# A change to a kernel

A Trainium2 kernel in Tile for eight cores. Each change is traced through the code before it is run; then its result is given, and at the end why.

## The inputs

From the reference program:

~~~python
kernel_name = 'mk_seq_preln_d2_jaxref_r4_ba83b3'
~~~

The reference program's inputs, by name, type and shape, before any split over the cores:

~~~text
L0_attn_x: bfloat16 [8, 512, 256]
L0_attn_Wq: bfloat16 [256, 256]
L0_attn_Aq: bfloat16 [256, 8]
L0_attn_Bq: bfloat16 [8, 256]
L0_attn_Wk: bfloat16 [256, 256]
L0_attn_Ak: bfloat16 [256, 8]
L0_attn_Bk: bfloat16 [8, 256]
L0_attn_Wv: bfloat16 [256, 256]
L0_attn_Av: bfloat16 [256, 8]
L0_attn_Bv: bfloat16 [8, 256]
L0_attn_Wp: bfloat16 [256, 256]
L0_ffn_gate_w: bfloat16 [8, 256]
L0_ffn_gate_bank: bfloat16 [8, 256, 512]
L0_ffn_up_bank: bfloat16 [8, 256, 512]
L0_ffn_down_bank: bfloat16 [8, 512, 256]
L1_attn_W_in: bfloat16 [3072, 256]
L1_attn_b_in: bfloat16 [3072]
L1_attn_W_out: bfloat16 [256, 1024]
L1_attn_b_out: bfloat16 [256]
L1_ffn_w_gate: bfloat16 [704, 256]
L1_ffn_w_up: bfloat16 [704, 256]
L1_ffn_w_down: bfloat16 [256, 704]
~~~

## The kernel

This version passes the check below.

~~~python
import numpy as np
from concourse import mybir
F32 = mybir.dt.float32
BF16 = mybir.dt.bfloat16
AF = mybir.ActivationFunctionType
ALU = mybir.AluOpType
AX = mybir.AxisListType
T = 512
NT = 4
D = 256
GR = 128
NG = 11
NSLOT = GR * NG
ALL8 = ("core_a", "core_b", "hbm")
def input_shard_spec():
    return {
        "L0_attn_x": (ALL8, None, None),
        "L1_attn_W_in": (ALL8, None),
        "L1_attn_W_out": (None, ALL8),
        "L1_ffn_w_gate": (ALL8, None),
        "L1_ffn_w_up": (ALL8, None),
        "L1_ffn_w_down": (ALL8, None),
    }
def _bf16_split(v, n):
    import ml_dtypes
    parts, rest = [], np.asarray(v, np.float64)
    for _ in range(n):
        p = rest.astype(np.float32).astype(ml_dtypes.bfloat16)
        parts.append(p)
        rest = rest - p.astype(np.float64)
    return parts
def _consts():
    import ml_dtypes
    bf = ml_dtypes.bfloat16
    start = 2.0 ** (-(2.0 ** (-(np.log2(16) - 3))))
    slopes = np.array([start * start**i for i in range(16)])
    kaug = np.zeros((128, 4, T), bf)
    qaug = np.zeros((128, 1), np.float32)
    j = np.arange(T)
    for h in range(16):
        g, p = divmod(h, 4)
        parts = _bf16_split(-slopes[h] * j, 3)
        for r in range(3):
            kaug[32 * p + 16 + r, g, :] = parts[r]
    for p in range(4):
        qaug[32 * p + 16 : 32 * p + 19, 0] = 1.0
    f = np.arange(32, dtype=np.float32) / 31.0
    theta = (10000.0**f).astype(np.float32)
    pos = np.arange(T, dtype=np.float32)[None, :] / theta[:, None]
    cos = np.tile(np.cos(pos), (4, 1)).astype(bf)
    sn = np.sin(pos)
    sin = np.concatenate([sn, -sn, sn, -sn], 0).astype(bf)
    ident = np.eye(128).astype(bf)
    mask = (np.arange(128)[None, :] >= np.arange(128)[:, None]).astype(bf)
    tri = (np.arange(128)[None, :] > np.arange(128)[:, None]).astype(bf)
    identf = np.eye(128).astype(np.float32)
    iota = np.tile(np.arange(NSLOT, dtype=np.uint16)[None, :], (128, 1))
    pidx = (np.arange(128)[:, None] + 128 * np.arange(NG)[None, :]).astype(np.float32)
    low = np.zeros((8, 8), np.float32)
    low[np.arange(8)[:, None] > np.arange(8)[None, :]] = 1.0
    sml = np.zeros((128, 8 + 64 + 16), np.float32)
    sml[:, 0:8] = np.arange(8, 0, -1)
    sml[:, 8:72] = low.reshape(1, 64)
    sml[:, 72:88] = np.arange(16)
    return dict(tri=tri, identf=identf, iota=iota, pidx=pidx, sml=sml, kaug=kaug, qaug=qaug, cos=cos, sin=sin, ident=ident, mask=mask)
def kernel(tc, ins, outs):
    import contextlib
    from concourse import bass
    nc = tc.nc
    out = outs[0]
    C = {k: nc.inline_tensor(v, name="cst_" + k) for k, v in _consts().items()}
    with contextlib.ExitStack() as es:
        P1 = es.enter_context(tc.sbuf_pool(name="p1", bufs=1))
        W2 = es.enter_context(tc.sbuf_pool(name="w2", bufs=2))
        W4 = es.enter_context(tc.sbuf_pool(name="w4", bufs=5))
        PB = es.enter_context(tc.psum_pool(name="pb", bufs=2))
        PS = es.enter_context(tc.psum_pool(name="ps", bufs=4))
        p0cm = tc.sbuf_pool(name="p0", bufs=1)
        P0 = p0cm.__enter__()
        def big(dt=F32, n=1024):
            return PB.tile([128, n], dt, name="pbig", tag="pbig")
        def small(shape=(128, 512), dt=F32):
            return PS.tile(list(shape), dt, name="psm", tag="psm")
        def cload(name, shape, dt, eng, pool=P1):
            t = pool.tile(shape, dt, name="c_" + name)
            eng.dma_start(out=t[:], in_=C[name][:])
            return t
        def sync_dep(a, b):
            tc.add_manual_dep(a.ins, b.ins.name, mybir.DependencyInfo(mybir.DependencyClass.Sync, mybir.DependencyReason.DATA), reason="order")
        xb = P0.tile([128, NT, D], BF16, name="xb")
        nc.sync.dma_start(out=xb[:], in_=ins["L0_attn_x"][0].rearrange("(t p) d -> p t d", p=128))
        ident = cload("ident", [128, 128], BF16, nc.scalar)
        wnat, anat, bnat = {}, {}, {}
        for n, eng in (("q", nc.sync), ("k", nc.scalar), ("v", nc.gpsimd)):
            wnat[n] = P0.tile([128, 2, D], BF16, name="wnat" + n)
            eng.dma_start(out=wnat[n][:], in_=ins["L0_attn_W" + n][:, :].rearrange("(c p) d -> p c d", p=128))
            anat[n] = P0.tile([128, 2, 8], BF16, name="anat" + n)
            eng.dma_start(out=anat[n][:], in_=ins["L0_attn_A" + n][:, :].rearrange("(c p) r -> p c r", p=128))
            bnat[n] = P0.tile([8, D], BF16, name="bnat" + n)
            eng.dma_start(out=bnat[n][:], in_=ins["L0_attn_B" + n][:, :])
        qaug = cload("qaug", [128, 1], F32, nc.sync)
        kaug = cload("kaug", [128, 4, T], BF16, nc.scalar, P0)
        mask = cload("mask", [128, 128], BF16, nc.sync)
        wp = P0.tile([128, 2, D], BF16, name="wp")
        nc.gpsimd.dma_start(out=wp[:], in_=ins["L0_attn_Wp"][:, :].rearrange("(c p) d -> p c d", p=128))
        gw = P0.tile([8, D], BF16, name="gw")
        nc.gpsimd.dma_start(out=gw[:], in_=ins["L0_ffn_gate_w"][:, :])
        win_s = P0.tile([128, 3, D], BF16, name="win_s")
        nc.gpsimd.dma_start(out=win_s[:], in_=ins["L1_attn_W_in"][:, :].rearrange("(c p) d -> p c d", p=128))
        wo_s = P0.tile([128, 2, 128], BF16, name="wo_s")
        nc.gpsimd.dma_start(out=wo_s[:], in_=ins["L1_attn_W_out"][:, :].rearrange("(c p) d -> p c d", p=128))
        NF = 512 + 704
        fw = P0.tile([88, NF], BF16, name="fw")
        nc.gpsimd.memset(fw[:, 512:1216], 1.0)
        nc.gpsimd.dma_start(out=fw[:, 0:256], in_=ins["L1_ffn_w_gate"][:, :])
        nc.gpsimd.dma_start(out=fw[:, 256:512], in_=ins["L1_ffn_w_up"][:, :])
        nc.gpsimd.dma_start(out=fw[0:32, 512:1216], in_=ins["L1_ffn_w_down"][:, :])
        tri = cload("tri", [128, 128], BF16, nc.sync)
        identf = cload("identf", [128, 128], F32, nc.sync, P0)
        iota = cload("iota", [128, NSLOT], mybir.dt.uint16, nc.sync, P0)
        pidx = cload("pidx", [128, NG], F32, nc.sync)
        sml = cload("sml", [128, 88], F32, nc.sync)
        cosT = cload("cos", [128, T], BF16, nc.sync)
        sinT = cload("sin", [128, T], BF16, nc.sync)
        brow = P1.tile([1, 2048], BF16, name="brow")
        nc.sync.dma_start(out=brow[:], in_=ins["L1_attn_b_in"][0:2048].unsqueeze(0))
        bv = P1.tile([128, 1024], BF16, name="bv")
        nc.sync.dma_start(out=bv[:], in_=ins["L1_attn_b_in"][2048:3072].unsqueeze(0).broadcast_to([128, 1024]))
        bo = P1.tile([128, D], BF16, name="bo")
        nc.sync.dma_start(out=bo[:], in_=ins["L1_attn_b_out"][:].unsqueeze(0).broadcast_to([128, D]))
        mhalf = P1.tile([128, 1], F32, name="mhalf")
        nc.vector.memset(mhalf[:], -0.5)
        ones = P1.tile([128, 128], BF16, name="ones")
        nc.vector.memset(ones[:], 1.0)
        gball = P1.tile([128, 8, 2, 512], BF16, name="gball", tag="m0")
        uball = P1.tile([128, 8, 2, 512], BF16, name="uball", tag="m1")
        dball = P1.tile([128, 8, 4, D], BF16, name="dball", tag="m2")
        x = P1.tile([128, NT, D], F32, name="x")
        nc.vector.tensor_copy(out=x[:], in_=xb[:])
        def ln_tile(t):
            st = W2.tile([128, 6], F32, name="st")
            mv = W2.tile([128, 2], F32, name="mv")
            nc.vector.bn_stats(out=st[:], in_=x[:, t, :])
            nc.vector.bn_aggr(out=mv[:], in_=st[:])
            rs = W2.tile([128, 1], F32, name="rs")
            nc.vector.tensor_scalar_add(rs[:], mv[:, 1:2], 1e-5)
            rstd = W2.tile([128, 1], F32, name="rstd")
            nc.gpsimd.tensor_tensor(out=rstd[:], in0=rs[:], in1=mhalf[:], op=ALU.pow)
            return mv, rstd
        def normalize(dst, t):
            mv, rstd = ln_tile(t)
            return nc.vector.tensor_scalar(out=dst, in0=x[:, t, :], scalar1=mv[:, 0:1], scalar2=rstd[:, 0:1], op0=ALU.subtract, op1=ALU.mult)
        def transposed(dst, src, eng):
            pt = small((128, 2, 128), BF16)
            for c in range(2):
                nc.tensor.transpose(pt[:, c, :], src[:, c * 128 : c * 128 + 128], ident[:])
            if eng is nc.scalar:
                return nc.scalar.copy(out=dst, in_=pt[:])
            return eng.tensor_copy(out=dst, in_=pt[:])
        xn = P0.tile([128, NT, D], BF16, name="xn", tag="xn")
        xT0 = P0.tile([128, 2, T], BF16, name="xT", tag="xT")
        for t in range(NT):
            normalize(xn[:, t, :], t)
            last = transposed(xT0[:, :, t * 128 : t * 128 + 128], xn[:, t, :], nc.scalar)
        wqk = {}
        for n in "qk":
            wqk[n] = P0.tile([128, 2, 16, 32], BF16, name="wT" + n)
            nc.gpsimd.memset(wqk[n][:], 0.0)
        wvT = P0.tile([128, 2, D], BF16, name="wTv")
        for n in "qkv":
            aT = P0.tile([8, D], BF16, name="aT" + n)
            pa = small((8, D), BF16)
            for c in range(2):
                nc.tensor.transpose(pa[:, c * 128 : (c + 1) * 128], anat[n][:, c, :], ident[:])
            nc.vector.tensor_scalar_mul(aT[:], pa[:], 2.0)
            pw = small((128, 2, D))
            for kc in range(2):
                for oc in range(2):
                    nc.tensor.matmul(pw[:, kc, oc * 128 : oc * 128 + 128], lhsT=wnat[n][:, oc, kc * 128 : kc * 128 + 128], rhs=ident[:], start=True, stop=False)
                    nc.tensor.matmul(pw[:, kc, oc * 128 : oc * 128 + 128], lhsT=bnat[n][:, kc * 128 : kc * 128 + 128], rhs=aT[:, oc * 128 : oc * 128 + 128], start=False, stop=True)
            if n == "v":
                nc.vector.tensor_copy(out=wvT[:], in_=pw[:])
            else:
                for kc in range(2):
                    nc.vector.tensor_copy(out=wqk[n][:, kc, :, 0:16], in_=pw[:, kc, :].rearrange("p (h e) -> p h e", e=16))
        wpT = P0.tile([128, 2, D], BF16, name="wpT")
        pp = small((128, 2, D), BF16)
        for g in range(2):
            for c in range(2):
                nc.tensor.transpose(pp[:, g, c * 128 : c * 128 + 128], wp[:, c, g * 128 : g * 128 + 128], ident[:])
        nc.vector.tensor_copy(out=wpT[:], in_=pp[:])
        gwT = P1.tile([128, 2, 8], BF16, name="gwT")
        pg = small((128, 2, 8), BF16)
        for c in range(2):
            nc.tensor.transpose(pg[:, c, :], gw[:, c * 128 : c * 128 + 128], ident[0:8, 0:8])
        nc.vector.tensor_copy(out=gwT[:], in_=pg[:])
        for e in range(0, 8, 2):
            for d_, nm in ((gball, "gate"), (uball, "up"), (dball, "down")):
                i_ = nc.sync.dma_start(out=d_[:, e : e + 2], in_=ins["L0_ffn_%s_bank" % nm][e : e + 2].rearrange("e (c p) h -> p e c h", p=128))
                sync_dep(i_, last)
        NPAIR = (4, 2, 1, 1)
        def attn_tile(t, score, pv, scale, mask_eng, prio=None):
            w = (t + 1) * 128
            for u in range(8 // NPAIR[t]):
                prs = range(u * NPAIR[t], (u + 1) * NPAIR[t])
                ps = big()
                for pi, pr in enumerate(prs):
                    for kb in range(t + 1):
                        for i in range(2):
                            o = i * 512 + pi * w + kb * 128
                            score(ps[:, o : o + 128], i, pr, kb)
                pt = W4.tile([128, 2, 512], BF16, name="pt", tag="pt")
                tot = NPAIR[t] * w
                nc.scalar.activation(out=pt[:, :, 0:tot], in_=ps[:].rearrange("p (i n) -> p i n", i=2)[:, :, 0:tot], func=AF.Exp, scale=scale)
                dg = pt[:, :, 0:tot].rearrange("p i (a n) -> p i a n", n=w)[:, :, :, t * 128 : w]
                mb = mask[:].unsqueeze(1).unsqueeze(1).broadcast_to([128, 2, NPAIR[t], 128])
                mask_eng.tensor_tensor(out=dg, in0=dg, in1=mb, op=ALU.mult)
                for pi, pr in enumerate(prs):
                    for i in range(2):
                        pv(pr, i, [(kb, pt[:, i, pi * w + kb * 128 : pi * w + kb * 128 + 128]) for kb in range(t + 1)])
        qT = P0.tile([128, 4, T], BF16, name="qT")
        kT = P0.tile([128, 4, T], BF16, name="kT")
        for g in range(4):
            pq = small()
            for kc in range(2):
                nc.tensor.matmul(pq[:], lhsT=wqk["q"][:, kc, 4 * g : 4 * g + 4, :].rearrange("p h e -> p (h e)"), rhs=xT0[:, kc, :], start=kc == 0, stop=kc == 1)
            nc.scalar.activation(out=qT[:, g, :], in_=pq[:], func=AF.Identity, bias=qaug[:, 0:1], scale=0.25)
            pk = small()
            for kc in range(2):
                nc.tensor.matmul(pk[:], lhsT=wqk["k"][:, kc, 4 * g : 4 * g + 4, :].rearrange("p h e -> p (h e)"), rhs=xT0[:, kc, :], start=kc == 0, stop=kc == 1)
            nc.vector.tensor_tensor(out=kT[:, g, :], in0=pk[:], in1=kaug[:, g, :], op=ALU.add)
        va = P0.tile([128, NT, 16, 17], BF16, name="va")
        nc.gpsimd.memset(va[:], 1.0)
        for t in range(NT):
            pv_ = small((128, D))
            for kc in range(2):
                nc.tensor.matmul(pv_[:], lhsT=xT0[:, kc, t * 128 : t * 128 + 128], rhs=wvT[:, kc, :], start=kc == 0, stop=kc == 1)
            nc.vector.tensor_copy(out=va[:, t, :, 0:16], in_=pv_[:].rearrange("p (h e) -> p h e", e=16))
        pay_a = [P0.tile([128, 384], BF16, name="pay_a%d" % kc) for kc in range(2)]
        pay_o = P0.tile([128, D], BF16, name="pay_o")
        pay_g = P0.tile([128, 2, 2, 88], BF16, name="pay_g")
        pay_d = P0.tile([88, 8, 32], BF16, name="pay_d")
        ev_a = [P1.tile([128, 8, 384], BF16, name="ev_a%d" % kc) for kc in range(2)]
        ev_o = P1.tile([128, 8, D], BF16, name="ev_o")
        ev_g = P1.tile([128, 8, 2, 2, 88], BF16, name="ev_g")
        ev_d = P1.tile([88, 8, 8, 32], BF16, name="ev_d")
        def quant(dst, src, parts, ncol, pool, tag, meng):
            nb = ncol // 16
            blk = lambda a: a.rearrange("p (b e) -> p b e", e=16)
            sc = pool.tile([parts, nb], F32, name="qsc", tag=tag + "sc")
            nc.vector.tensor_reduce(out=sc[:], in_=blk(src), axis=AX.X, op=ALU.max, apply_absolute_value=True)
            nc.vector.tensor_scalar(out=sc[:], in0=sc[:], scalar1=1.0 / 6.0, scalar2=1e-12, op0=ALU.mult, op1=ALU.max)
            ri = pool.tile([parts, nb], F32, name="qri", tag=tag + "ri")
            nc.vector.reciprocal(ri[:], sc[:])
            nc.vector.tensor_scalar(out=ri[:], in0=ri[:], scalar1=1.0 - 2.0**-22, scalar2=None, op0=ALU.mult)
            xs = pool.tile([parts, ncol], F32, name="qx", tag=tag + "x")
            meng.tensor_tensor(out=blk(xs[:]), in0=blk(src), in1=ri[:].unsqueeze(2).broadcast_to([parts, nb, 16]), op=ALU.mult)
            cc = pool.tile([parts, ncol], F32, name="qc", tag=tag + "c")
            nc.scalar.activation(out=cc[:], in_=xs[:], func=AF.Abs, scale=float(2**22))
            xr = pool.tile([parts, ncol], F32, name="qr", tag=tag + "r")
            nc.vector.scalar_tensor_tensor(out=xr[:], in0=cc[:], scalar=float(2**22), in1=xs[:], op0=ALU.max, op1=ALU.add)
            nc.vector.scalar_tensor_tensor(out=xs[:], in0=cc[:], scalar=float(2**22), in1=xr[:], op0=ALU.max, op1=ALU.subtract, reverse1=True)
            meng.tensor_tensor(out=blk(dst), in0=blk(xs[:]), in1=sc[:].unsqueeze(2).broadcast_to([parts, nb, 16]), op=ALU.mult)
        def prep_attn_weights():
            for kc in range(2):
                pw = small((128, 384), BF16)
                for c in range(3):
                    nc.tensor.transpose(pw[:, c * 128 : c * 128 + 128], win_s[:, c, kc * 128 : kc * 128 + 128], ident[:])
                nc.vector.tensor_copy(out=pay_a[kc][:], in_=pw[:])
            pw = small((128, D), BF16)
            for c in range(2):
                nc.tensor.transpose(pw[:, c * 128 : c * 128 + 128], wo_s[:, c, :], ident[:])
            nc.vector.tensor_copy(out=pay_o[:], in_=pw[:])
            with tc.collective(replica_groups=[list(range(8))], shared_outs=[ev_a[0][:], ev_a[1][:], ev_o[:]], sems=1) as cc:
                (recv,) = cc.sems
                for dst, src in ((ev_a[0][:], pay_a[0][:]), (ev_a[1][:], pay_a[1][:]), (ev_o[:], pay_o[:])):
                    cc.remote_dma_broadcast_einops(dst, src, remote_sem=recv, repeat="R p f -> S p R f")
                cc.wait_inc(recv, 48, acquire=[ev_a[0][:], ev_a[1][:], ev_o[:]])
        def prep_ffn_weights():
            fq = P0.tile([88, NF], BF16, name="fq")
            quant(fq[:], fw[:], 88, NF, P0, "wq", nc.gpsimd)
            pw = small((128, 4, 88), BF16)
            for m in range(2):
                for kc in range(2):
                    nc.tensor.transpose(pw[:, 2 * m + kc, :], fq[:, m * 256 + kc * 128 : m * 256 + kc * 128 + 128], ident[0:88, 0:88])
            nc.vector.tensor_copy(out=pay_g[:].rearrange("p m c f -> p (m c) f"), in_=pw[:])
            pw = small((88, 8, 32), BF16)
            for c in range(8):
                nc.tensor.transpose(pw[:, c, :], fq[0:32, 512 + c * 88 : 512 + c * 88 + 88], ident[0:32, 0:32])
            nc.vector.tensor_copy(out=pay_d[:], in_=pw[:])
            with tc.collective(replica_groups=[list(range(8))], shared_outs=[ev_g[:], ev_d[:]], sems=1) as cc:
                (recv,) = cc.sems
                fl = lambda t, s: t[:].rearrange(s)
                cc.remote_dma_broadcast_einops(fl(ev_g, "p r m c f -> p r (m c f)"), fl(pay_g, "p m c f -> p (m c f)"), remote_sem=recv, repeat="R p f -> S p R f")
                cc.remote_dma_broadcast_einops(fl(ev_d, "p r m c -> p r (m c)"), fl(pay_d, "p m c -> p (m c)"), remote_sem=recv, repeat="R p f -> S p R f")
                cc.wait_inc(recv, 32, acquire=[ev_g[:], ev_d[:]])
        xT1 = P0.tile([128, 2, T], BF16, name="xT1", tag="xT1")
        xn1 = P0.tile([128, NT, D], BF16, name="xn1", tag="xn1")
        pl = P0.tile([128, NT, 8], F32, name="lg")
        for t in range(NT):
            po = small((128, 16, 17))
            def score(ap, i, pr, kb, t=t):
                g, p = pr % 4, 32 * (2 * (pr // 4) + i)
                nc.tensor.matmul(ap, lhsT=kT[p : p + 32, g, kb * 128 : kb * 128 + 128], rhs=qT[p : p + 32, g, t * 128 : t * 128 + 128], start=True, stop=True)
            def pv(pr, i, blocks, po=po):
                h = 4 * (pr % 4) + 2 * (pr // 4) + i
                for kb, b in blocks:
                    nc.tensor.matmul(po[:, h, :], lhsT=b, rhs=va[:, kb, h, :], start=kb == 0, stop=kb == len(blocks) - 1)
            attn_tile(t, score, pv, 1.0, nc.vector)
            rc = W2.tile([128, 16], F32, name="rc")
            nc.vector.reciprocal(rc[:], po[:, :, 16])
            ot = W2.tile([128, D], BF16, name="ot")
            nc.vector.tensor_tensor(out=ot[:].rearrange("p (h e) -> p h e", e=16), in0=po[:, :, 0:16], in1=rc[:].unsqueeze(2).broadcast_to([128, 16, 16]), op=ALU.mult)
            oT = W2.tile([128, 2, 128], BF16, name="oT")
            transposed(oT[:], ot[:], nc.vector)
            py = small((128, D))
            for c in range(2):
                nc.tensor.matmul(py[:], lhsT=oT[:, c, :], rhs=wpT[:, c, :], start=c == 0, stop=c == 1)
            nc.vector.tensor_tensor(out=x[:, t, :], in0=x[:, t, :], in1=py[:], op=ALU.add)
            normalize(xn1[:, t, :], t)
            transposed(xT1[:, :, t * 128 : t * 128 + 128], xn1[:, t, :], nc.vector)
            pg = small((128, 8))
            for kc in range(2):
                nc.tensor.matmul(pg[:], lhsT=xT1[:, kc, t * 128 : t * 128 + 128], rhs=gwT[:, kc, :], start=kc == 0, stop=kc == 1)
            nc.vector.tensor_copy(out=pl[:, t, :], in_=pg[:])
        prep_attn_weights()
        prep_ffn_weights()
        b48 = lambda a: a.unsqueeze(2).broadcast_to([128, NT, 8])
        mx = P1.tile([128, NT], F32, name="mx")
        wt = P1.tile([128, NT, 8], F32, name="wt")
        oh = P1.tile([128, NT, 8], BF16, name="oh")
        nc.vector.tensor_reduce(out=mx[:], in_=pl[:], axis=AX.X, op=ALU.max)
        nc.vector.tensor_tensor(out=wt[:], in0=pl[:], in1=b48(mx[:]), op=ALU.is_ge)
        nc.vector.tensor_tensor(out=wt[:], in0=wt[:], in1=sml[:, 0:8].unsqueeze(1).broadcast_to([128, NT, 8]), op=ALU.mult)
        nc.vector.tensor_reduce(out=mx[:], in_=wt[:], axis=AX.X, op=ALU.max)
        nc.vector.tensor_tensor(out=oh[:], in0=wt[:], in1=b48(mx[:]), op=ALU.is_equal)
        pc = small((128, 8))
        for j in range(NT):
            nc.tensor.matmul(pc[:], lhsT=ones[:], rhs=oh[:, j, :], start=j == 0, stop=j == NT - 1)
        pr_ = small((128, NT, 8))
        for t in range(NT):
            for j in range(t + 1):
                nc.tensor.matmul(pr_[:, t, :], lhsT=(tri if j == t else ones)[:], rhs=oh[:, j, :], start=j == 0, stop=j == t)
        ntl = P1.tile([128, 8], F32, name="ntl")
        nc.vector.tensor_scalar(out=ntl[:], in0=pc[:], scalar1=1.0 / GR, scalar2=(GR - 1.0) / GR - 0.5 + 0.5 / GR, op0=ALU.mult, op1=ALU.add)
        nc.vector.tensor_scalar(out=ntl[:], in0=ntl[:], scalar1=float(2**23), scalar2=-float(2**23), op0=ALU.add, op1=ALU.add)
        pre = P0.tile([128, 8, 8], F32, name="pre")
        nc.vector.tensor_tensor(out=pre[:], in0=ntl[:].unsqueeze(1).broadcast_to([128, 8, 8]), in1=sml[:, 8:72].rearrange("p (a b) -> p a b", a=8), op=ALU.mult)
        st8 = P1.tile([128, 8], F32, name="st8")
        nc.vector.tensor_reduce(out=st8[:], in_=pre[:], axis=AX.X, op=ALU.add)
        st64 = P1.tile([128, 8], F32, name="st64")
        nc.vector.tensor_scalar_mul(st64[:], st8[:], float(GR))
        sv = P0.tile([128, NT, 8], F32, name="sv")
        nc.vector.tensor_tensor(out=sv[:], in0=pr_[:], in1=st64[:].unsqueeze(1).broadcast_to([128, NT, 8]), op=ALU.add)
        nc.vector.tensor_tensor(out=sv[:], in0=sv[:], in1=oh[:], op=ALU.mult)
        slot = P1.tile([128, NT], F32, name="slot")
        nc.vector.tensor_reduce(out=slot[:], in_=sv[:], axis=AX.X, op=ALU.add)
        gm = P0.tile([128, NT, NSLOT], BF16, name="gm")
        for t in range(NT):
            nc.vector.tensor_scalar(out=gm[:, t, :], in0=iota[:], scalar1=slot[:, t : t + 1], scalar2=None, op0=ALU.is_equal)
        inc = P1.tile([1, 8], F32, name="inc")
        nc.vector.tensor_tensor(out=inc[:], in0=st8[0:1, :], in1=ntl[0:1, :], op=ALU.add)
        cmp_ = P0.tile([1, 16, 8], F32, name="cmp")
        nc.vector.tensor_tensor(out=cmp_[:], in0=inc[:].unsqueeze(1).broadcast_to([1, 16, 8]), in1=sml[0:1, 72:88].unsqueeze(2).broadcast_to([1, 16, 8]), op=ALU.is_le)
        eid = P1.tile([1, 16], F32, name="eid")
        nc.vector.tensor_reduce(out=eid[:], in_=cmp_[:], axis=AX.X, op=ALU.add)
        eidi = P1.tile([1, 16], mybir.dt.int32, name="eidi")
        nc.vector.tensor_scalar(out=eidi[:], in0=eid[:], scalar1=7.0, scalar2=1024.0, op0=ALU.min, op1=ALU.mult)
        xg = P0.tile([128, 2, NSLOT], BF16, name="xg")
        for s0 in range(0, NSLOT, 512):
            n = min(512, NSLOT - s0)
            for kc in range(2):
                pgt = small((128, n))
                for t in range(NT):
                    nc.tensor.matmul(pgt[:], lhsT=xn1[:, t, kc * 128 : kc * 128 + 128], rhs=gm[:, t, s0 : s0 + n], start=t == 0, stop=t == NT - 1)
                if kc:
                    nc.scalar.copy(out=xg[:, kc, s0 : s0 + n], in_=pgt[:])
                else:
                    nc.vector.tensor_copy(out=xg[:, kc, s0 : s0 + n], in_=pgt[:])
        psl = small()
        for t in range(NT):
            nc.tensor.matmul(psl[:, t * 128 : t * 128 + 128], lhsT=slot[:, t : t + 1].broadcast_to([128, 128]), rhs=identf[:], start=True, stop=True)
        srow = P0.tile([128, T], mybir.dt.uint16, name="srow")
        nc.scalar.copy(out=srow[:], in_=psl[:])
        gt = P0.tile([128, NG, T], BF16, name="gt")
        for c in range(NG):
            nc.vector.tensor_scalar(out=gt[:, c, :], in0=srow[:], scalar1=pidx[:, c : c + 1], scalar2=None, op0=ALU.is_equal)
        y = P0.tile([128, NG, D], BF16, name="y")
        gbf = gball[:].rearrange("p e c h -> p (e c h)")
        ubf = uball[:].rearrange("p e c h -> p (e c h)")
        dbf = dball[:].rearrange("p e c h -> p (e c h)")
        for j in range(NG):
            off = nc.tensor.value_load(eidi[0:1, j : j + 1], min_val=0, max_val=7 * 1024)
            pa = big()
            for m, wb in ((0, gbf), (1, ubf)):
                for kc in range(2):
                    nc.tensor.matmul(pa[:, m * 512 : m * 512 + 512], lhsT=xg[:, kc, j * GR : j * GR + GR], rhs=wb[:, bass.ds(off + kc * 512, 512)], start=kc == 0, stop=kc == 1)
            sl = W2.tile([128, 512], BF16, name="sl")
            nc.scalar.activation(out=sl[:], in_=pa[:, 0:512], func=AF.Silu)
            hg = W2.tile([128, 512], BF16, name="hg")
            nc.vector.tensor_tensor(out=hg[:], in0=sl[:], in1=pa[:, 512:1024], op=ALU.mult)
            ph = small((128, 4, 128), BF16)
            for c in range(4):
                nc.tensor.transpose(ph[:, c, :], hg[:, c * 128 : c * 128 + 128], ident[:])
            hT = W2.tile([128, 4, 128], BF16, name="hT")
            nc.scalar.copy(out=hT[:], in_=ph[:])
            py = small((128, D))
            for c in range(4):
                nc.tensor.matmul(py[:], lhsT=hT[:, c, :], rhs=dbf[:, bass.ds(off + c * 256, 256)], start=c == 0, stop=c == 3)
            nc.vector.tensor_copy(out=y[:, j, :], in_=py[:])
        pX = big()
        for t in range(NT):
            for c in range(NG):
                nc.tensor.matmul(pX[:, t * D : t * D + D], lhsT=gt[:, c, t * 128 : t * 128 + 128], rhs=y[:, c, :], start=c == 0, stop=c == NG - 1)
            nc.vector.tensor_tensor(out=x[:, t, :], in0=x[:, t, :], in1=pX[:, t * D : t * D + D], op=ALU.add)
        p0cm.__exit__(None, None, None)
        L1 = es.enter_context(tc.sbuf_pool(name="l1", bufs=1, reuse_waits="tile"))
        L2 = es.enter_context(tc.sbuf_pool(name="l2", bufs=2, reuse_waits="tile"))
        evf = [ev_a[kc][:].rearrange("p r f -> p (r f)") for kc in range(2)]
        qk = P1.tile([128, NT, 16, 128], BF16, name="qk", tag="m0")
        sw = P1.tile([128, NT, 16, 128], BF16, name="sw", tag="m1")
        rq = P1.tile([128, NT, 16, 128], BF16, name="rq", tag="m2")
        vt = L1.tile([128, NT, 16, 65], BF16, name="vt")
        nc.gpsimd.memset(vt[:, :, :, 64:65], 1.0)
        ob = L1.tile([128, NT, D], BF16, name="ob")
        every = L1.tile([128, NT, 8, D], BF16, name="every")
        fin = [None] * NT
        for t in range(NT):
            ts_ = slice(t * 128, t * 128 + 128)
            xn2 = L2.tile([128, D], BF16, name="xn2")
            normalize(xn2[:], t)
            xT2 = L2.tile([128, 2, 128], BF16, name="xT2")
            transposed(xT2[:], xn2[:], nc.vector)
            nc.gpsimd.tensor_tensor(out=x[:, t, :], in0=x[:, t, :], in1=bo[:], op=ALU.add)
            for c4 in range(4):
                pq = small((128, 4, 128))
                for c in range(4):
                    cc_ = c4 * 4 + c
                    nc.tensor.matmul(pq[:, c, :], lhsT=brow[0:1, cc_ * 128 : cc_ * 128 + 128], rhs=ones[0:1, :], start=True, stop=False)
                    for kc in range(2):
                        nc.tensor.matmul(pq[:, c, :], lhsT=evf[kc][:, cc_ * 128 : cc_ * 128 + 128], rhs=xT2[:, kc, :], start=False, stop=kc == 1)
                nc.scalar.copy(out=qk[:, t, c4 * 4 : c4 * 4 + 4, :], in_=pq[:])
            for blk in range(4):
                src = (blk ^ 1) * 32
                nc.sync.dma_start(out=sw[blk * 32 : blk * 32 + 32, t], in_=qk[src : src + 32, t])
            t1 = L2.tile([128, 16, 128], BF16, name="t1")
            t2 = L2.tile([128, 16, 128], BF16, name="t2")
            cb = cosT[:, ts_].unsqueeze(1).broadcast_to([128, 16, 128])
            sb = sinT[:, ts_].unsqueeze(1).broadcast_to([128, 16, 128])
            nc.vector.tensor_tensor(out=t1[:], in0=qk[:, t], in1=sb, op=ALU.mult)
            nc.gpsimd.tensor_tensor(out=t2[:], in0=sw[:, t], in1=cb, op=ALU.mult)
            nc.vector.tensor_tensor(out=rq[:, t], in0=t1[:], in1=t2[:], op=ALU.add)
            for hf in range(2):
                pv_ = small()
                for kc in range(2):
                    nc.tensor.matmul(pv_[:], lhsT=xT2[:, kc, :], rhs=evf[kc][:, 2048 + hf * 512 : 2048 + hf * 512 + 512], start=kc == 0, stop=kc == 1)
                nc.vector.tensor_tensor(out=vt[:, t, hf * 8 : hf * 8 + 8, 0:64], in0=pv_[:].rearrange("p (h e) -> p h e", e=64), in1=bv[:, hf * 512 : hf * 512 + 512].rearrange("p (h e) -> p h e", e=64), op=ALU.add)
            ot = L2.tile([128, 1024], BF16, name="ot1")
            cur = {}
            def score(ap, i, pr, kb, t=t):
                p = 64 * i
                nc.tensor.matmul(ap, lhsT=rq[p : p + 64, kb, 8 + pr, :], rhs=rq[p : p + 64, t, pr, :], start=True, stop=True)
            def pv(pr, i, blocks, ot=ot, cur=cur):
                h = 2 * pr + i
                if h % 4 == 0:
                    cur["po"] = small((128, 4, 65))
                po = cur["po"]
                for kb, b in blocks:
                    nc.tensor.matmul(po[:, h % 4, :], lhsT=b, rhs=vt[:, kb, h, :], start=kb == 0, stop=kb == len(blocks) - 1)
                if h % 4 == 3:
                    rc = W2.tile([128, 4], F32, name="rc4")
                    nc.vector.reciprocal(rc[:], po[:, :, 64])
                    nc.vector.tensor_tensor(out=ot[:, (h - 3) * 64 : (h + 1) * 64].rearrange("p (h e) -> p h e", e=64), in0=po[:, :, 0:64], in1=rc[:].unsqueeze(2).broadcast_to([128, 4, 64]), op=ALU.mult)
            attn_tile(t, score, pv, 0.125, nc.vector)
            pt = small((128, 8, 128), BF16)
            for c in range(8):
                nc.tensor.transpose(pt[:, c, :], ot[:, c * 128 : c * 128 + 128], ident[:])
            oT = L2.tile([128, 8, 128], BF16, name="oT1")
            nc.vector.tensor_copy(out=oT[:], in_=pt[:])
            py = small((128, D))
            for c in range(8):
                nc.tensor.matmul(py[:], lhsT=oT[:, c, :], rhs=ev_o[:, c, :], start=c == 0, stop=c == 7)
            nc.vector.tensor_tensor(out=x[:, t, :], in0=x[:, t, :], in1=py[:], op=ALU.add)
            xn3 = L2.tile([128, D], F32, name="xnf")
            normalize(xn3[:], t)
            xq = L2.tile([128, D], BF16, name="xq")
            quant(xq[:], xn3[:], 128, D, L2, "fx", nc.vector if t == 3 else nc.gpsimd)
            xqT = L2.tile([128, 2, 128], BF16, name="xqT")
            transposed(xqT[:], xq[:], nc.vector)
            h = L2.tile([128, 704], F32, name="h")
            for hf in range(2):
                pa = [small((128, 352)) for _ in range(2)]
                for m in range(2):
                    for kc in range(2):
                        nc.tensor.matmul(pa[m][:], lhsT=xqT[:, kc, :], rhs=ev_g[:, hf * 4 : hf * 4 + 4, m, kc, :], start=kc == 0, stop=kc == 1)
                sg = L2.tile([128, 352], F32, name="sg")
                nc.scalar.activation(out=sg[:], in_=pa[0][:], func=AF.Tanh, scale=0.5)
                nc.vector.scalar_tensor_tensor(out=sg[:], in0=sg[:], scalar=1.0, in1=pa[0][:], op0=ALU.add, op1=ALU.mult)
                nc.vector.scalar_tensor_tensor(out=h[:, hf * 352 : hf * 352 + 352], in0=sg[:], scalar=0.5, in1=pa[1][:], op0=ALU.mult, op1=ALU.mult)
            hq = L2.tile([128, 704], BF16, name="hq")
            quant(hq[:], h[:], 128, 704, L2, "fh", nc.vector if t == 3 else nc.gpsimd)
            pt = small((88, 8, 128), BF16)
            for c in range(8):
                nc.tensor.transpose(pt[:, c, :], hq[:, c * 88 : c * 88 + 88], ident[:])
            hqT = L2.tile([88, 8, 128], BF16, name="hqT")
            nc.vector.tensor_copy(out=hqT[:], in_=pt[:])
            py = small((128, D))
            for c in range(8):
                nc.tensor.matmul(py[:], lhsT=hqT[:, c, :], rhs=ev_d[:, :, c, :], start=c == 0, stop=c == 7)
            nc.vector.tensor_tensor(out=ob[:, t, :], in0=x[:, t, :], in1=py[:], op=ALU.add)
        with tc.collective(replica_groups=[list(range(8))], shared_outs=[every[:]], sems=NT) as cc:
            for t in range(NT):
                cc.remote_dma_broadcast_einops(every[:, t], ob[:, t, :], remote_sem=cc.sems[t], repeat="R p f -> S p R f")
                cc.wait_inc(cc.sems[t], 16, acquire=[every[:, t]])
        for t in range(NT):
            (nc.sync if t % 2 else nc.scalar).dma_start(out=out[:, t * 128 : t * 128 + 128, :].rearrange("r p d -> p r d"), in_=every[:, t])
~~~

## The check

Each version is built for the chip and then run in the instruction-level simulator with its race detector on. The run must end, and the outputs must be finite and agree with the reference within bounds. A version can fail by a data race, a semaphore race, a deadlock, NaN or inf, wrong values, a read of memory that it has not written, or a refusal by the build. The simulator fills memory that was never written with NaN and refuses most reads of bytes that still belong to an earlier tile. Tile gives a tile its slot at its first write; tiles of one tag take their slots in the order in which the code first writes them, while other ready work may be reordered; a deadlock over slots is found when the kernel is built.

## Change 1, to the kernel above

~~~diff
--- before.py
+++ after.py
@@ -74,13 +74,17 @@
         W2 = es.enter_context(tc.sbuf_pool(name="w2", bufs=2))
         W4 = es.enter_context(tc.sbuf_pool(name="w4", bufs=5))
         PB = es.enter_context(tc.psum_pool(name="pb", bufs=2))
-        PS = es.enter_context(tc.psum_pool(name="ps", bufs=4))
+        PS = es.enter_context(tc.psum_pool(name="ps", bufs=1))
         p0cm = tc.sbuf_pool(name="p0", bufs=1)
         P0 = p0cm.__enter__()
         def big(dt=F32, n=1024):
             return PB.tile([128, n], dt, name="pbig", tag="pbig")
-        def small(shape=(128, 512), dt=F32):
-            return PS.tile(list(shape), dt, name="psm", tag="psm")
+        flip = [0]
+        def small(shape=(128, 512), dt=F32, tag="C"):
+            if tag == "C":
+                flip[0] ^= 1
+                tag = "C%d" % flip[0]
+            return PS.tile(list(shape), dt, name="ps" + tag, tag=tag)
         def cload(name, shape, dt, eng, pool=P1):
             t = pool.tile(shape, dt, name="c_" + name)
             eng.dma_start(out=t[:], in_=C[name][:])
@@ -137,21 +141,21 @@
         dball = P1.tile([128, 8, 4, D], BF16, name="dball", tag="m2")
         x = P1.tile([128, NT, D], F32, name="x")
         nc.vector.tensor_copy(out=x[:], in_=xb[:])
-        def ln_tile(t):
-            st = W2.tile([128, 6], F32, name="st")
-            mv = W2.tile([128, 2], F32, name="mv")
+        def ln_tile(t, tag):
+            st = W2.tile([128, 6], F32, name="st", tag="st" + tag)
+            mv = W2.tile([128, 2], F32, name="mv", tag="mv" + tag)
             nc.vector.bn_stats(out=st[:], in_=x[:, t, :])
             nc.vector.bn_aggr(out=mv[:], in_=st[:])
-            rs = W2.tile([128, 1], F32, name="rs")
+            rs = W2.tile([128, 1], F32, name="rs", tag="rs" + tag)
             nc.vector.tensor_scalar_add(rs[:], mv[:, 1:2], 1e-5)
-            rstd = W2.tile([128, 1], F32, name="rstd")
+            rstd = W2.tile([128, 1], F32, name="rstd", tag="rstd" + tag)
             nc.gpsimd.tensor_tensor(out=rstd[:], in0=rs[:], in1=mhalf[:], op=ALU.pow)
             return mv, rstd
-        def normalize(dst, t):
-            mv, rstd = ln_tile(t)
+        def normalize(dst, t, tag):
+            mv, rstd = ln_tile(t, tag)
             return nc.vector.tensor_scalar(out=dst, in0=x[:, t, :], scalar1=mv[:, 0:1], scalar2=rstd[:, 0:1], op0=ALU.subtract, op1=ALU.mult)
-        def transposed(dst, src, eng):
-            pt = small((128, 2, 128), BF16)
+        def transposed(dst, src, eng, tag="C"):
+            pt = small((128, 2, 128), BF16, tag)
             for c in range(2):
                 nc.tensor.transpose(pt[:, c, :], src[:, c * 128 : c * 128 + 128], ident[:])
             if eng is nc.scalar:
@@ -160,7 +164,7 @@
         xn = P0.tile([128, NT, D], BF16, name="xn", tag="xn")
         xT0 = P0.tile([128, 2, T], BF16, name="xT", tag="xT")
         for t in range(NT):
-            normalize(xn[:, t, :], t)
+            normalize(xn[:, t, :], t, "a")
             last = transposed(xT0[:, :, t * 128 : t * 128 + 128], xn[:, t, :], nc.scalar)
         wqk = {}
         for n in "qk":
@@ -263,11 +267,11 @@
             meng.tensor_tensor(out=blk(dst), in0=blk(xs[:]), in1=sc[:].unsqueeze(2).broadcast_to([parts, nb, 16]), op=ALU.mult)
         def prep_attn_weights():
             for kc in range(2):
-                pw = small((128, 384), BF16)
+                pw = small((128, 384), BF16, "B")
                 for c in range(3):
                     nc.tensor.transpose(pw[:, c * 128 : c * 128 + 128], win_s[:, c, kc * 128 : kc * 128 + 128], ident[:])
                 nc.vector.tensor_copy(out=pay_a[kc][:], in_=pw[:])
-            pw = small((128, D), BF16)
+            pw = small((128, D), BF16, "B")
             for c in range(2):
                 nc.tensor.transpose(pw[:, c * 128 : c * 128 + 128], wo_s[:, c, :], ident[:])
             nc.vector.tensor_copy(out=pay_o[:], in_=pw[:])
@@ -279,12 +283,12 @@
         def prep_ffn_weights():
             fq = P0.tile([88, NF], BF16, name="fq")
             quant(fq[:], fw[:], 88, NF, P0, "wq", nc.gpsimd)
-            pw = small((128, 4, 88), BF16)
+            pw = small((128, 4, 88), BF16, "B")
             for m in range(2):
                 for kc in range(2):
                     nc.tensor.transpose(pw[:, 2 * m + kc, :], fq[:, m * 256 + kc * 128 : m * 256 + kc * 128 + 128], ident[0:88, 0:88])
             nc.vector.tensor_copy(out=pay_g[:].rearrange("p m c f -> p (m c) f"), in_=pw[:])
-            pw = small((88, 8, 32), BF16)
+            pw = small((88, 8, 32), BF16, "B")
             for c in range(8):
                 nc.tensor.transpose(pw[:, c, :], fq[0:32, 512 + c * 88 : 512 + c * 88 + 88], ident[0:32, 0:32])
             nc.vector.tensor_copy(out=pay_d[:], in_=pw[:])
@@ -297,8 +301,9 @@
         xT1 = P0.tile([128, 2, T], BF16, name="xT1", tag="xT1")
         xn1 = P0.tile([128, NT, D], BF16, name="xn1", tag="xn1")
         pl = P0.tile([128, NT, 8], F32, name="lg")
-        for t in range(NT):
-            po = small((128, 16, 17))
+        ots = []
+        for t in range(NT):
+            po = small((128, 16, 17), tag="A")
             def score(ap, i, pr, kb, t=t):
                 g, p = pr % 4, 32 * (2 * (pr // 4) + i)
                 nc.tensor.matmul(ap, lhsT=kT[p : p + 32, g, kb * 128 : kb * 128 + 128], rhs=qT[p : p + 32, g, t * 128 : t * 128 + 128], start=True, stop=True)
@@ -309,15 +314,18 @@
             attn_tile(t, score, pv, 1.0, nc.vector)
             rc = W2.tile([128, 16], F32, name="rc")
             nc.vector.reciprocal(rc[:], po[:, :, 16])
-            ot = W2.tile([128, D], BF16, name="ot")
+            ot = W4.tile([128, D], BF16, name="ot", tag="ot0")
+            ots.append(ot)
             nc.vector.tensor_tensor(out=ot[:].rearrange("p (h e) -> p h e", e=16), in0=po[:, :, 0:16], in1=rc[:].unsqueeze(2).broadcast_to([128, 16, 16]), op=ALU.mult)
+        for t in range(NT):
+            ot = ots[t]
             oT = W2.tile([128, 2, 128], BF16, name="oT")
             transposed(oT[:], ot[:], nc.vector)
             py = small((128, D))
             for c in range(2):
                 nc.tensor.matmul(py[:], lhsT=oT[:, c, :], rhs=wpT[:, c, :], start=c == 0, stop=c == 1)
             nc.vector.tensor_tensor(out=x[:, t, :], in0=x[:, t, :], in1=py[:], op=ALU.add)
-            normalize(xn1[:, t, :], t)
+            normalize(xn1[:, t, :], t, "b")
             transposed(xT1[:, :, t * 128 : t * 128 + 128], xn1[:, t, :], nc.vector)
             pg = small((128, 8))
             for kc in range(2):
@@ -355,7 +363,7 @@
         nc.vector.tensor_tensor(out=sv[:], in0=sv[:], in1=oh[:], op=ALU.mult)
         slot = P1.tile([128, NT], F32, name="slot")
         nc.vector.tensor_reduce(out=slot[:], in_=sv[:], axis=AX.X, op=ALU.add)
-        gm = P0.tile([128, NT, NSLOT], BF16, name="gm")
+        gm = P0.tile([128, NT, NSLOT], BF16, name="gm", tag="wqx")
         for t in range(NT):
             nc.vector.tensor_scalar(out=gm[:, t, :], in0=iota[:], scalar1=slot[:, t : t + 1], scalar2=None, op0=ALU.is_equal)
         inc = P1.tile([1, 8], F32, name="inc")
@@ -382,7 +390,7 @@
             nc.tensor.matmul(psl[:, t * 128 : t * 128 + 128], lhsT=slot[:, t : t + 1].broadcast_to([128, 128]), rhs=identf[:], start=True, stop=True)
         srow = P0.tile([128, T], mybir.dt.uint16, name="srow")
         nc.scalar.copy(out=srow[:], in_=psl[:])
-        gt = P0.tile([128, NG, T], BF16, name="gt")
+        gt = P0.tile([128, NG, T], BF16, name="gt", tag="wqr")
         for c in range(NG):
             nc.vector.tensor_scalar(out=gt[:, c, :], in0=srow[:], scalar1=pidx[:, c : c + 1], scalar2=None, op0=ALU.is_equal)
         y = P0.tile([128, NG, D], BF16, name="y")
@@ -399,12 +407,12 @@
             nc.scalar.activation(out=sl[:], in_=pa[:, 0:512], func=AF.Silu)
             hg = W2.tile([128, 512], BF16, name="hg")
             nc.vector.tensor_tensor(out=hg[:], in0=sl[:], in1=pa[:, 512:1024], op=ALU.mult)
-            ph = small((128, 4, 128), BF16)
+            ph = small((128, 4, 128), BF16, "B")
             for c in range(4):
                 nc.tensor.transpose(ph[:, c, :], hg[:, c * 128 : c * 128 + 128], ident[:])
             hT = W2.tile([128, 4, 128], BF16, name="hT")
             nc.scalar.copy(out=hT[:], in_=ph[:])
-            py = small((128, D))
+            py = small((128, D), tag="A")
             for c in range(4):
                 nc.tensor.matmul(py[:], lhsT=hT[:, c, :], rhs=dbf[:, bass.ds(off + c * 256, 256)], start=c == 0, stop=c == 3)
             nc.vector.tensor_copy(out=y[:, j, :], in_=py[:])
@@ -415,6 +423,7 @@
             nc.vector.tensor_tensor(out=x[:, t, :], in0=x[:, t, :], in1=pX[:, t * D : t * D + D], op=ALU.add)
         p0cm.__exit__(None, None, None)
         L1 = es.enter_context(tc.sbuf_pool(name="l1", bufs=1, reuse_waits="tile"))
+        L4 = es.enter_context(tc.sbuf_pool(name="l4", bufs=4, reuse_waits="tile"))
         L2 = es.enter_context(tc.sbuf_pool(name="l2", bufs=2, reuse_waits="tile"))
         evf = [ev_a[kc][:].rearrange("p r f -> p (r f)") for kc in range(2)]
         qk = P1.tile([128, NT, 16, 128], BF16, name="qk", tag="m0")
@@ -424,16 +433,16 @@
         nc.gpsimd.memset(vt[:, :, :, 64:65], 1.0)
         ob = L1.tile([128, NT, D], BF16, name="ob")
         every = L1.tile([128, NT, 8, D], BF16, name="every")
-        fin = [None] * NT
+        ots = []
         for t in range(NT):
             ts_ = slice(t * 128, t * 128 + 128)
             xn2 = L2.tile([128, D], BF16, name="xn2")
-            normalize(xn2[:], t)
+            normalize(xn2[:], t, "c")
             xT2 = L2.tile([128, 2, 128], BF16, name="xT2")
-            transposed(xT2[:], xn2[:], nc.vector)
+            transposed(xT2[:], xn2[:], nc.vector, "B")
             nc.gpsimd.tensor_tensor(out=x[:, t, :], in0=x[:, t, :], in1=bo[:], op=ALU.add)
             for c4 in range(4):
-                pq = small((128, 4, 128))
+                pq = small((128, 4, 128), tag="B" if t or c4 % 2 else "C")
                 for c in range(4):
                     cc_ = c4 * 4 + c
                     nc.tensor.matmul(pq[:, c, :], lhsT=brow[0:1, cc_ * 128 : cc_ * 128 + 128], rhs=ones[0:1, :], start=True, stop=False)
@@ -451,11 +460,12 @@
             nc.gpsimd.tensor_tensor(out=t2[:], in0=sw[:, t], in1=cb, op=ALU.mult)
             nc.vector.tensor_tensor(out=rq[:, t], in0=t1[:], in1=t2[:], op=ALU.add)
             for hf in range(2):
-                pv_ = small()
+                pv_ = small(tag="B")
                 for kc in range(2):
                     nc.tensor.matmul(pv_[:], lhsT=xT2[:, kc, :], rhs=evf[kc][:, 2048 + hf * 512 : 2048 + hf * 512 + 512], start=kc == 0, stop=kc == 1)
                 nc.vector.tensor_tensor(out=vt[:, t, hf * 8 : hf * 8 + 8, 0:64], in0=pv_[:].rearrange("p (h e) -> p h e", e=64), in1=bv[:, hf * 512 : hf * 512 + 512].rearrange("p (h e) -> p h e", e=64), op=ALU.add)
-            ot = L2.tile([128, 1024], BF16, name="ot1")
+            ot = L4.tile([128, 1024], BF16, name="ot1")
+            ots.append(ot)
             cur = {}
             def score(ap, i, pr, kb, t=t):
                 p = 64 * i
@@ -463,7 +473,7 @@
             def pv(pr, i, blocks, ot=ot, cur=cur):
                 h = 2 * pr + i
                 if h % 4 == 0:
-                    cur["po"] = small((128, 4, 65))
+                    cur["po"] = small((128, 4, 65), tag="A")
                 po = cur["po"]
                 for kb, b in blocks:
                     nc.tensor.matmul(po[:, h % 4, :], lhsT=b, rhs=vt[:, kb, h, :], start=kb == 0, stop=kb == len(blocks) - 1)
@@ -472,6 +482,8 @@
                     nc.vector.reciprocal(rc[:], po[:, :, 64])
                     nc.vector.tensor_tensor(out=ot[:, (h - 3) * 64 : (h + 1) * 64].rearrange("p (h e) -> p h e", e=64), in0=po[:, :, 0:64], in1=rc[:].unsqueeze(2).broadcast_to([128, 4, 64]), op=ALU.mult)
             attn_tile(t, score, pv, 0.125, nc.vector)
+        for t in range(NT):
+            ot = ots[t]
             pt = small((128, 8, 128), BF16)
             for c in range(8):
                 nc.tensor.transpose(pt[:, c, :], ot[:, c * 128 : c * 128 + 128], ident[:])
@@ -482,7 +494,7 @@
                 nc.tensor.matmul(py[:], lhsT=oT[:, c, :], rhs=ev_o[:, c, :], start=c == 0, stop=c == 7)
             nc.vector.tensor_tensor(out=x[:, t, :], in0=x[:, t, :], in1=py[:], op=ALU.add)
             xn3 = L2.tile([128, D], F32, name="xnf")
-            normalize(xn3[:], t)
+            normalize(xn3[:], t, "d")
             xq = L2.tile([128, D], BF16, name="xq")
             quant(xq[:], xn3[:], 128, D, L2, "fx", nc.vector if t == 3 else nc.gpsimd)
             xqT = L2.tile([128, 2, 128], BF16, name="xqT")
~~~

### Trace

1. The hunks in order.
 - PS goes to bufs=1, and `small` takes a tag; the default "C" flips between C1 and C0.
 - `ln_tile`/`normalize` take a tag suffix, and `transposed` takes a PSUM tag.
 - The preparation tiles `pw` go to B, and layer 0's `po` to A.
 - Layer 0's loop splits in two, with `ot` kept in W4 under "ot0".
 - `gm` takes tag "wqx" and `gt` takes "wqr", both in P0.
 - Expert `ph` goes to B and `py` to A.
 - A new pool L4 appears, and the unused `fin` is replaced by `ots`.
 - Layer 1's loop splits after `attn_tile`; `ot1` sits in L4, projections use B or C, and `po` uses A.

2. PSUM space. `big` is [128,1024] fp32, 4096 B, two banks, times bufs=2: four banks. PS now has tags C0, C1, A and B, one bank each: four. The total is eight, the figure the Trainium skill's PSUM page gives. The largest tiles are (128,4,128) fp32 at 2048 B, (128,8,128) bf16 at 2048 B, and A's (128,16,17) fp32 at 1088 B. Each fits a bank.

3. Calls and names. The four `normalize` calls pass "a", "b", "c" and "d". `transposed(xT2[:], xn2[:], nc.vector, "B")` lands on the `tag` parameter. `small((128, 384), BF16, "B")` is positional and matches. The `tag` inside `quant` is its own parameter. `fin` has no other use. No call lacks an argument.

4. Does a tile of a one-slot tag stay live across the next first write of that tag?
 - Weights loop: `pa` on C1 is read into `aT`, and `pw` on C0 is read into `wqk` or `wvT`; alternate slots.
 - `pc` and `pr_` are consecutive C tiles, hence distinct banks. `ntl` and `sv` read them before the first `pgt` in the code.
 - FFN: `pa = [small((128, 352)) for _ in range(2)]` gets both C slots. The last reader, `scalar_tensor_tensor` into `h`, precedes the next pair for hf=1, and `hqT`'s `pt` after that.
 - Layer 0 `po` on A lives through one `attn_tile`, which takes only PB tiles; `rc` and `ot` then read it before t+1.
 - Layer 1 `po` on A is made at h%4==0 and read at h%4==3, so h=0..3, 4..7, up to 12..15 never overlap.
 - B: each `pw`, `ph`, `pq`, `pv_` or `pt` of `transposed(xT2[:], ...)` is copied out before the next B tile.
 No such overlap exists.

5. Can reordered work form a cycle over slots? First writes within a tag follow code order, so the slots the earliest unfinished instruction needs can only be held by tiles first written earlier in the code. By step 4 the readers of such a tile on a one-slot tag come before the new tile's first write and finish without the new tile. In the written order the split loops keep four `ot` tiles live: "ot0" has W4's 5 slots, and `ot1` has L4's 4. Had `ot` remained in a two-slot pool, t=2 would wait for a reader placed after the loop. No cycle remains.

6. Dataflow of layer 0's split. `x[:, t, :]` is updated in the second loop and read by `normalize(..., "b")` after it; the first loop does not touch `x`. The `score`/`pv` closures run only inside the first loop and bind `t` and `po` by default argument. The second loop takes `ots[t]` for t=0..3. `pl` is complete before routing. Values are unchanged.

7. Layer 1's split. For t=3, `score` reads `rq[..., kb, ...]` for kb 0..3 and `pv` reads `vt[:, kb, h, :]`, all written by the same first loop except `vt`'s column 64, which the memset before that loop writes. In the passing code `x` gains `bo` and then `py`; here every t gains `bo` in loop one, after `normalize(..., "c")` reads it, and `py` in loop two, on Vector. Tile tracks the GpSimd to Vector dependence on `x`. `ev_o`, `ev_g` and `ev_d` come from earlier collectives with `acquire`. This holds.

8. Shared P0 tags. `xs` under "wqx" is [88,1216] fp32, 4864 B; `gm` is 4×1408×2 = 11264 B. The slot takes the larger. `prep_ffn_weights()` is called before `gm` is made, and the last read of `xs` is the multiply into `fq`, which needs neither `gm` nor routing. `xr` under "wqr" has its last read in the second `scalar_tensor_tensor`, before `gt`. Both reuses become tracked release waits. `gm` writes all 1408 columns for each t, and `gt` all 512 for each c, so no stale bytes are read.

9. SBUF first phase, bytes per partition with 32 B padding. P1 adds to 90112. W2 is 1024 for the 16 statistics tags, plus rc 128, oT 1024, sl, hg and hT 6144, rc4 64: 8384. W4 is 10240 + 2560 = 12800. That is 111296. P0 adds to 93472 with the sharing, total 204768. The usable 208 KiB is 212992, so 8224 remains.

10. SBUF second phase, which shrank in margin.
 - L1: vt 8320, ob 2048, every 16384, sum 26752. L4: 4×2048 = 8192.
 - L2 per buffer: xn2 512, xT2 512, t1 and t2 8192, xnf 1024, xq 512, xqT 512, fx 3200, h 2816, sg 1408, hq 1408, fh 8832, hqT 2048, oT1 2048, sum 33024; doubled 66048.
 - Together 100992, and with 111296 it makes 212288. That is 704 B below 212992.
 The passing code's first phase, by the same count, is 108992 + 103200 = 212192, so the allocator demonstrably accepts nearly this level. It fits, though the margin is thin and the skill gives the usable size as approximate.

11. Does L4 over the former P0 bytes race? It opens after `p0cm.__exit__` with `reuse_waits="tile"`, as L1 and L2 do, so each first write waits on the old accessors. `every` keeps its place within L1, the same on every core, and the collective's shared output declaration is unchanged.

12. Accumulation and engines. Every matmul group begins with start=True, and groups in one bank run one after another: in `pq`, brow starts and kc=1 stops before the next c. No GpSimd instruction gains a PSUM operand. Bank reuse between TensorE and its readers goes through tile releases.

13. Weighing. No step produced a fault. The riskiest items are the 704 B left in the second phase and the one-slot PSUM tags; the sums in step 10 and the reader-before-next-writer order in step 4 close them. The forecast is a pass, with a build refusal for space as the main residual risk.

Verdict before the run: it passes the check (chance of passing: 83 in 100).

### Result

The version passed the check.

## Why change 1 passed

A near version was refused by the build:

~~~text
ValueError: Not enough space for pool "p0" with 100.78125 kb per partition, max_allocated=0 in MemoryType.SB. There was 99.15625 kb per partition left
Pool allocated at kernel.py:94
~~~

From that version to this one:

~~~diff
--- before.py
+++ after.py
@@ -364,5 +364,5 @@
         slot = P1.tile([128, NT], F32, name="slot")
         nc.vector.tensor_reduce(out=slot[:], in_=sv[:], axis=AX.X, op=ALU.add)
-        gm = P0.tile([128, NT, NSLOT], BF16, name="gm")
+        gm = P0.tile([128, NT, NSLOT], BF16, name="gm", tag="wqx")
         for t in range(NT):
             nc.vector.tensor_scalar(out=gm[:, t, :], in0=iota[:], scalar1=slot[:, t : t + 1], scalar2=None, op0=ALU.is_equal)
@@ -391,5 +391,5 @@
         srow = P0.tile([128, T], mybir.dt.uint16, name="srow")
         nc.scalar.copy(out=srow[:], in_=psl[:])
-        gt = P0.tile([128, NG, T], BF16, name="gt")
+        gt = P0.tile([128, NG, T], BF16, name="gt", tag="wqr")
         for c in range(NG):
             nc.vector.tensor_scalar(out=gt[:, c, :], in0=srow[:], scalar1=pidx[:, c : c + 1], scalar2=None, op0=ALU.is_equal)
~~~

The deciding place is the first-phase SBUF budget, and `tag="wqx"` and `tag="wqr"` keep it right.

The suffixed statistics tags add 768 B per partition to W2. Moving `ot` into W4 under "ot0" frees 1024 B of W2 and takes 2560 B. The net growth is 2304 B.

In the near version `gm` and `gt` have slots of their own. P0 then needs 100.78125 kb, which is 103200 B, against 99.15625 kb, 101536 B. It is 1664 B short, so the build refuses it. The two tags are the only lines that differ. Each lets an 11264 B tile share the slot of a 4864 B quantisation tile, saving 4864 B, so 9728 B together: P0 becomes 93472 B and 8064 B remain.

The passing kernel kept `gm` and `gt` separate too. Its pools opened ahead of P0 were 2304 B smaller, which left 640 B.

Sharing is sound because `prep_ffn_weights()` stands before `gm` and `gt`. The last read of `xs` is the multiply into `fq`, the last read of `xr` is the second `scalar_tensor_tensor`, and neither needs routing. Tile makes the later writes wait for those reads.

The deciding rule, from the message with the language's slot rule: a pool must fit in what is left, and tiles of one tag share slots sized to the largest.

The trace in hindsight. The forecast was right. Step 9 decided it, with step 8 showing that the shared slots are dead before reuse. Its P0 figure of 93472 and step 10's 103200 agree with the message.

Step 9, "8224 remains", is false: 101536 − 93472 = 8064. Step 10, "That is 704 B below 212992", is right as a subtraction but is not the margin: the same 101536 is free for the second-phase pools, and 101536 − 100992 = 544. Step 13, "the 704 B left in the second phase", takes it as the margin and is false. Recounting the pools ahead gives 111296, so the limit is likely 212832, 160 B under the 208 KiB that the trace took.

The pass settles the doubt about space and slot deadlock in the build and simulator. A chip run: not run.

To carry over. When a change adds tags or moves tiles into pools with more buffers, sum each phase's SBUF in bytes, and for every tile given an existing tag find the old tile's last read and check that it does not depend on the new tile.
